# A change to a kernel

A Trainium2 kernel in raw Bass. Each change is traced through the code before it is run; then its result is given, and at the end why.

## The kernel

This version passes the check below. Parts that the changes do not touch are left out, as marked.

~~~python
from contextlib import ExitStack
import concourse.bass as bass
from concourse import mybir
F32 = mybir.dt.float32
BF16 = mybir.dt.bfloat16
I32 = mybir.dt.int32
ALU = mybir.AluOpType
ACT = mybir.ActivationFunctionType
AX = mybir.AxisListType
P = 128
EPS = 1e-5
NEG_BIG = -1.0e38
CH = 16
# ... lines 14 to 20 left out
BLK = 256
# ... lines 22 to 26 left out
    def __init__(self, x, src, gat_W, w1, w2):
        self.N, self.D = x.shape
        self.E = src.shape[0]
        self.H = gat_W.shape[1]
        self.HD = gat_W.shape[2]
        self.NT = -(-self.N // P)
        self.TAIL = self.N - (self.NT - 1) * P
        self.NX1, self.F1 = w1.shape[0], w1.shape[2]
        self.NX2, self.F2 = w2.shape[0], w2.shape[2]
        self.CAP = -(-5 * self.N // (4 * self.NX2))
        self.CT = -(-self.CAP // P)
        self.HW = self.HD + 1
        self.W = self.H * self.HW + 1
        self.G1 = (2 * self.N + self.NX1 * (TOK1 - 1)) // TOK1
        self.G2 = self.NX2 * -(-self.CAP // TOK2)
        self.ROWS = self.NT * P
        self.BLOCKS = -(-self.E // BLK)
        self.BG = -(-(self.BLOCKS + 1) // P)
        self.PARTS = -(-self.E // P)
        self.PG = -(-self.PARTS // P)
        self.BATCH = -(-(self.BLOCKS + self.NT) // STEPS)
        self.SG = -(-(self.BATCH * STEPS + STEPS) // P)
        self.SUPER = 2 * -(-(self.PARTS + self.N) // (2 * P))
        assert self.ROWS > self.N and self.PG * P <= self.BG * P * (BLK // P)
        assert self.NT == GROUP * GROUP
        self.G1 += self.G1 % 2
        self.G2 += self.G2 % 2
        assert self.D == 2 * P and self.NT % GROUP == 0
class Core:
    def __init__(self, nc, ctx):
        self.nc, self.ctx = nc, ctx
        self.used = []
    def sem(self, name):
        self.used.append(self.nc.alloc_semaphore(name))
        return self.used[-1]
# ... lines 62 to 65 left out
    def sems(self, name, n):
        return [self.sem(f"{name}_{j}") for j in range(n)]
    def sb(self, ctx, name, shape, dt=F32):
        return ctx.enter_context(self.nc.sbuf_tensor(name, shape, dt))
    def ps(self, ctx, name, shape, dt=F32):
        return ctx.enter_context(self.nc.psum_tensor(name, shape, dt))
    def dram(self, name, shape, dt=F32):
        return self.nc.dram_tensor(name, shape, dt, kind="Internal").ap()
class Chain:
    def __init__(self, eng, sem, start=0):
        self.eng, self.sem, self.n = eng, sem, start
    def mark(self, ins):
        ins.then_inc(self.sem, 1)
        self.n = self.n + 1
    def link(self, ins):
        self.mark(ins)
        self.eng.wait_ge(self.sem, self.n)
# ... lines 83 to 85 left out
    def __init__(self, nc, engine, row, depth, lag, top):
        self.nc, self.engine, self.row, self.depth, self.lag, self.top = nc, engine, row, depth, lag, top
        self.at = {}
# ... lines 89 to 97 left out
def staged(eng, steps, stages, depth, tables=()):
    def tick(i, j):
        for s, stage in stages:
            back, slot = (0, j - s) if j >= s else (1, j - s + depth)
            if not isinstance(i, int):
                stage(i - back, slot, i * depth + (j - s), False)
            elif 0 <= i * depth + j - s < steps:
                stage(i - back, slot, i * depth + j - s, i == back)
    def fetch(i):
        for table in tables:
            table.fetch(i)
    rounds = steps // depth
    for i in range(2):
        fetch(i)
        for j in range(depth):
            tick(i, j)
    with eng.Fori(2, rounds) as i:
        fetch(i)
        for j in range(depth):
            tick(i, j)
    if any(lag for lag, _ in stages):
        fetch(rounds)
    for j in range(max(lag for lag, _ in stages)):
        tick(rounds, j)
# ... lines 122 to 125 left out
def setup(k, S, ins, C):
    nc = k.nc
    ld = k.sem("weights_loaded")
# ... lines 129 to 131 left out
    with ExitStack() as ctx:
# ... lines 133 to 138 left out
        pt = k.ps(ctx, "wfb_ps", [P, 4, P])
        block = ctx.enter_context(nc.Block())
        def row(v):
# ... lines 142 to 198 left out
def project_nodes(k, S, C, tag, x_res, rhs, n_out, out_sb, xn_all=None, load_x=None, affine=None, zeroed=(), xn_rows=None):
# ... lines 200 to 206 left out
    tp = k.sem(f"{tag}_rows_transposed")
# ... lines 208 to 213 left out
    with ExitStack() as ctx:
# ... lines 215 to 220 left out
        xn = k.sb(ctx, f"{tag}_xn", [P, GROUP, S.D])
        xT = k.sb(ctx, f"{tag}_xT", [P, GROUP, 2, P])
        pt = k.ps(ctx, f"{tag}_pt", [P, 2, 512])
# ... lines 224 to 228 left out
        def _(sp):
            if load_x is not None:
                sp.wait_ge(xl, 1)
                full, tail = rows_of(load_x, S)
                for g in range(S.NT // GROUP):
                    hi = min((g + 1) * GROUP, S.NT - 1)
# ... lines 235 to 330 left out
                def transpose(j):
                    pe.wait_ge(ln, g * ops + (head + (j + 1) * per_row))
                    if j >= 2:
                        pe.wait_ge(tc, g * GROUP + (j - 1))
                    for c in range(2):
                        last = pe.transpose(pt[:, j % 2, c * P:(c + 1) * P], xn[:, j, c * P:(c + 1) * P],
                                            C.ident[:, :])
                    last.then_inc(tp, 1)
# ... lines 339 to 354 left out
def store_gat_tables(k, S, C, pr, T):
# ... lines 356 to 358 left out
    with ExitStack() as ctx:
        rest = k.sb(ctx, "terms_rest", [P, S.NT, S.H])
        block = ctx.enter_context(nc.Block())
        @block.sync
        def _(sp):
            sp.wait_ge(ca, 3)
            for i in range(S.NT // GROUP):
                a, b = i * GROUP, (i + 1) * GROUP
                sp.dma_start(T.h[a * P:b * P, :].rearrange("(i p) d -> p i d", p=P), pr[:, a:b, 0:S.W]).then_inc(st, 16)
# ... lines 368 to 379 left out
def edge_lists(k, S, ins, T):
    nc = k.nc
    BG = S.BG
    full = S.E // (BLK * P)
    rest = S.BLOCKS - 1 - full * P
    tail = S.E - (S.BLOCKS - 1) * BLK
    assert full == BG - 1 and 0 < rest < P - 1 and 0 < tail < BLK
    pd = k.sem("edge_pads_written")
    ld = k.sem("edge_lists_loaded")
    ch = k.sem("edge_lists_chain")
    st = k.sem("edge_lists_stored")
    with ExitStack() as ctx:
# ... lines 392 to 400 left out
        hi = k.sb(ctx, "src_hi", [P, BG * BLK], BF16)
        lo = k.sb(ctx, "src_lo", [P, BG * BLK], BF16)
        block = ctx.enter_context(nc.Block())
        src, dst = ins["src"], ins["dst"]
        at = full * P * BLK
# ... lines 406 to 409 left out
        def _(pool):
            pool.memset(si[:, full, :], FAR_SRC).then_inc(pd, 1)
            pool.memset(di[:, full, :], FAR_DST).then_inc(pd, 1)
            pool.memset(di[0:1, 0, 0:1], -1).then_inc(pd, 1)
# ... lines 414 to 427 left out
        def _(sp):
            sp.wait_ge(pd, 3)
            for out, data in loads:
                sp.dma_start(out, data, allow_slow_non_contiguous=True).then_inc(ld, 16)
# ... lines 432 to 441 left out
            for n, out, data in stores:
                sp.wait_ge(ch, n)
                sp.dma_start(out, data).then_inc(st, 16)
            sp.wait_ge(st, 16 * len(stores))
        @block.vector
        def _(dve):
# ... lines 448 to 450 left out
            dve.wait_ge(pd, 3)
            dve.wait_ge(ld, 16 * len(loads))
# ... lines 453 to 461 left out
            c.mark(dve.scalar_tensor_tensor(out=flat(low), in0=flat(hi_i), scalar=-float(P), in1=flat(si),
                                            op0=ALU.mult, op1=ALU.add))
            c.mark(dve.scalar_tensor_tensor(out=val[:, :, :], in0=di[:, :, own], scalar=float(S.NT), in1=hi_i[:, :, :],
# ... lines 465 to 515 stand in the diff
    zr = k.sem("zeros_written")
    ch = k.sem("tables_chain")
    io = k.sem("tables_iota")
    rr = k.sem("step_rows_counted")
    bp = k.sem("step_rows_spread")
    bs = k.sem("step_blocks_ready")
# ... lines 522 to 528 left out
    bi = k.sem("unit_parts_ready")
    ub = k.sem("unit_first_spread")
    ws = k.sem("step_windows_stored")
    sg = k.sems("step_rows_gathered", SG)
    sd = k.sem("step_rows_local")
    sv = k.sem("step_rows_stored")
# ... lines 535 to 545 stand in the diff
        e0 = k.sb(ctx, "block_first_window", [1, NB], I32)
        e1 = k.sb(ctx, "block_last_window", [1, NB], I32)
        gf = k.sb(ctx, "window_first", [1, NB])
        gl_f = k.sb(ctx, "window_last", [1, NB])
        row = k.sb(ctx, "step_count_rows", [1, 2, NB])
# ... lines 551 to 558 left out
        sb = k.sb(ctx, "step_block", [P, SG])
# ... lines 560 to 568 left out
        pc = k.sb(ctx, "part_units_summed", [P, PG])
        pl = k.sb(ctx, "part_places", [P, PG], I32)
# ... lines 571 to 602 stand in the diff
            pieces = []
            if lo:
                pieces.append((out[0:1, lo:PG], bass.AP(tensor=dst.tensor, offset=first + lo * P, ap=[[PG * P, 1], [P, PG - lo], [1, 1]])[:, :, 0]))
                pieces.append((out[1:rows, :], bass.AP(tensor=dst.tensor, offset=first + PG * P, ap=[[PG * P, rows - 1], [P, PG], [1, 1]])[:, :, 0]))
# ... lines 607 to 616 left out
        def _(sp):
            ends = dst[0:(NB - 1) * BLK].rearrange("(a b e) -> a b e", a=1, e=BLK)
            last = dst[(NB - 1) * BLK:S.E].rearrange("(a e) -> a e", a=1)
            sp.dma_start(d0[:, 0:NB - 1], ends[:, :, 0], allow_slow_non_contiguous=True).then_inc(ld, 16)
            sp.dma_start(d1[:, 0:NB - 1], ends[:, :, BLK - 1], allow_slow_non_contiguous=True).then_inc(ld, 16)
            sp.dma_start(d0[:, NB - 1:NB], last[:, 0:1]).then_inc(ld, 16)
            sp.dma_start(d1[:, NB - 1:NB], last[:, S.E - (NB - 1) * BLK - 1:]).then_inc(ld, 16)
            sp.wait_ge(pd, 1)
            for out, data in part_loads:
# ... lines 626 to 632 stand in the diff
            sp.wait_ge(us, 16 * PG)
            sp.dma_start(us_r[:, :, :], T.steps[0:NQ * P, :].rearrange("(s p) c -> p s c", p=P),
                         allow_slow_non_contiguous=True).then_inc(ur, 16)
            for j in range(SG):
# ... lines 637 to 643 left out
                                 allow_slow_non_contiguous=True).then_inc(sv, 16)
                sp.wait_ge(xc, j + 1)
# ... lines 646 to 658 stand in the diff
            pool.memset(pe_i[:, 1, :], 1).then_inc(io, 1)
            pool.memset(pe_i[:, 2, :], 0).then_inc(io, 1)
            pool.wait_ge(io, 3)
            pool.memset(pe_i[0:1, 2, 0:1], -1).then_inc(pd, 1)
# ... lines 663 to 665 left out
            for j in range(PG):
                pool.indirect_dma_start(
                    out=T.steps[:, :], out_offset=bass.IndirectOffsetOnAxis(ap=pl[:, j:j + 1], axis=0),
                    in_=pv[:, j, :], in_offset=None).then_inc(us, 16)
            pool.wait_ge(bs, 1)
            for j in range(SG):
# ... lines 672 to 684 stand in the diff
            dve.memset(zero[:, :], 0.0).then_inc(zr, 1)
            c.mark(dve.memset(zrow[:, :], 0.0))
            c.mark(dve.memset(row[:, :, :], 0.0))
# ... lines 688 to 692 left out
            dve.wait_ge(pd, 1)
# ... lines 694 to 699 left out
            dve.nop(nofuse=True).then_inc(ut, 1)
            dve.wait_ge(ld, 64)
# ... lines 702 to 711 left out
            dve.nop(nofuse=True).then_inc(rr, 1)
# ... lines 713 to 715 left out
            dve.nop(nofuse=True).then_inc(ui, 1)
# ... lines 717 to 726 left out
            c.link(dve.tensor_tensor(sw[:, :], kn[:, 0:SG], ss[:, :], ALU.subtract))
            c.link(dve.tensor_scalar(sw[:, :], sw[:, :], float(S.NT - 1), None, ALU.min))
# ... lines 729 to 742 stand in the diff
                                              pg[:, A_COL:A_COL + 2 * NQ].rearrange("p (s c) -> p c s", c=2)[:, a, :], 0.0,
# ... lines 744 to 761 stand in the diff
            c.link(dve.tensor_scalar(w_i[:, :], w_i[:, :], P.bit_length() - 1, None, ALU.arith_shift_right))
            c.mark(dve.tensor_copy(C.swin[:, :], w_i[0:1, :]))
# ... lines 764 to 767 left out
        def _(pe):
# ... lines 769 to 775 left out
            for j in range(SG):
                pe.wait_ge(sg[j], 16)
                if j >= 1:
                    pe.wait_ge(xc, j)
# ... lines 780 to 813 stand in the diff
    NB = S.BATCH
    RING = 4
    FEATS = W - 1
# ... lines 817 to 824 left out
    li = k.sems("gat_sources_loaded", RING)
    lg = k.sems("gat_flags_loaded", RING)
    lt = k.sems("gat_targets_loaded", 2)
    ga = k.sems("gat_rows_gathered", RING)
# ... lines 829 to 833 left out
    vr = k.sem("gat_dst_terms_read")
# ... lines 835 to 838 left out
    cs = k.sem("gat_tile_carries_ready")
# ... lines 840 to 850 left out
    with ExitStack() as ctx:
# ... lines 852 to 885 left out
        def until(eng, sem, value):
            if not isinstance(value, int) or value > 0:
                eng.wait_ge(sem, value)
# ... lines 889 to 902 left out
        def _(sp):
            sp.dma_start(tab[:, :], T.window.rearrange("(b k) -> b k", b=1)).then_inc(wt, 16)
            def turn(n):
                sp.wait_ge(ot, n + 1)
                sp.nop(nofuse=True)
                until(sp, oc, n)
                sp.nop(nofuse=True)
                sp.dma_start_transpose(ob[:, :, :], oT[:, :, :].rearrange("p t e -> p (t e)")).then_inc(tr, 16)
            def slot(n, i, a):
# ... lines 912 to 918 left out
                sp.dma_start(idx[:, b, :], T.idx[bass.ds(n, 1), :, :].rearrange("a p t -> p (a t)")).then_inc(li[b], 16)
# ... lines 920 to 925 left out
                sp.dma_start(lst[:, b, :, :], T.least[:, bass.ds(n * TILES, TILES)].partition_broadcast(H)).then_inc(lg[b], 16)
# ... lines 927 to 933 left out
        def _(pool):
            pool.iota(sel_i[:, :], pattern=[[H, TILES]], base=0, channel_multiplier=-1).then_inc(io, 1)
            def slot(n, i, a):
# ... lines 937 to 942 left out
                for t in range(TILES):
                    pool.indirect_dma_start(
                        out=g[:, b, t, :], out_offset=None, in_=T.h[:, :],
                        in_offset=bass.IndirectOffsetOnAxis(ap=idx[:, b, t:t + 1], axis=0)).then_inc(ga[b], 16)
            rounds(pool, slot, 0)
        @block.scalar
        def _(act):
# ... lines 950 to 970 left out
            def onehots(n, a):
                b = a % RING
                if a >= RING:
                    act.wait_ge(sc, n * STEPS - STEPS * (RING - 1))
                act.wait_ge(tr, n * 16 + 16)
                nc.scalar.copy(o[:, b, :, :], ob[:, :, :]).then_inc(oc, 1)
# ... lines 977 to 1117 left out
        def _(pe):
# ... lines 1119 to 1122 left out
            def factors(j, a):
# ... lines 1124 to 1127 left out
                first = o[0:1, a % RING, 0, :]
# ... lines 1129 to 1197 left out
def gat_finish(k, S, C, acc, x_res, x_dram):
    nc = k.nc
    NT, H, HD, HW, D = S.NT, S.H, S.HD, S.HW, S.D
    NG = NT // GROUP
# ... lines 1202 to 1211 left out
        last = NG - 1
# ... lines 1213 to 1251 left out
        for at in range(0, flat.shape[1], ZCOLS):
# ... lines 1253 to 1256 left out
def gnn_split(k, S, C, T, z, x_res, zb3):
    nc = k.nc
    NG, W = S.NT // GROUP, S.D
# ... lines 1260 to 1300 left out
            def rest(out, data, n, g):
                dve.wait_ge(pc, 3 * g + n)
                dve.tensor_tensor(out[:, :, 0:P], data[:, :, 0:P], zf3[:, g % 2, :, n - 1, :], ALU.subtract)
                return dve.tensor_tensor(out[:, :, P:2 * P], data[:, :, P:2 * P], zb3[:, at(g), n - 1, :], ALU.subtract)
# ... lines 1305 to 1334 left out
def gnn_dense(k, S, C, T, z, x_res, zb3, acc):
    nc = k.nc
    NT, NQ, NC = S.NT, S.SUPER, CHUNKS
# ... lines 1338 to 1342 left out
    HITS = 2
    PAIRS = CHUNK * DUO // HITS
# ... lines 1345 to 1361 left out
    with ExitStack() as ctx:
# ... lines 1363 to 1375 left out
        py = k.ps(ctx, "back_ps", [P, 512])
# ... lines 1377 to 1396 left out
            def load(q):
                if q >= SLOTS:
                    sp.wait_ge(oh, NC // DUO * (q - SLOTS + 1))
                sp.dma_start(ct[:, q % SLOTS, :, :].rearrange("p a u -> p (a u)"), T.codes[q, :, :])\
                  .then_inc(cl[q % SLOTS], 16)
            def turn(q):
                sp.wait_ge(ae, NC * (q + 1))
                if q:
                    sp.wait_ge(te, 16 * q)
                if q >= SLOTS:
                    sp.wait_ge(yf, PARTS * ((q - SLOTS) // 2 + 1))
                sp.dma_start_transpose(AV[:, q % SLOTS, :].rearrange("p (h n) -> p h n", h=NT),
                                       AT[:, q % 2, :, :].rearrange("p h v -> p (h v)")).then_inc(te, 16)
# ... lines 1410 to 1416 left out
        def _(pool):
            pool.iota(i2_i[:, :], pattern=[[1, 2 * P]], base=0, channel_multiplier=0).then_inc(io, 1)
            for s in range(NQ):
# ... lines 1420 to 1422 left out
                pool.indirect_dma_start(
                    out=zfv[:, s % SLOTS, :], out_offset=None, in_=T.zf3[:, :],
                    in_offset=bass.IndirectOffsetOnAxis(ap=C.vnode[:, s:s + 1], axis=0)).then_inc(zg[r % 2], 16)
        @block.vector
        def _(dve):
# ... lines 1428 to 1433 left out
            def onehots(q, r, k, c):
                n = c // DUO % SLOTS
                if c == 0:
                    dve.wait_ge(cl[k % SLOTS], r * 16 + 16)
                until(dve, bu, q * NC + (c + DUO - DUO * SLOTS))
                at = slice(CHUNK * c, CHUNK * (c + DUO))
                for out, w, a in ((ol, P, 1), (oj, NT, 0)):
                    shape = [P, PAIRS, w, HITS]
                    last = dve.tensor_tensor(out[:, n, :, :, :],
                                             ct[:, k % SLOTS, a, at].rearrange("p (u t) -> p u t", t=HITS).unsqueeze(2)
                                             .to_broadcast(shape),
                                             io_b[:, 0:w, :].unsqueeze(1).to_broadcast(shape), ALU.is_equal)
                last.then_inc(oh, 1)
# ... lines 1447 to 1466 left out
            def sums(q, k, c):
                if c == 1 and 2 <= k <= NQ + 1:
                    add_back(q, k)
                if c % 2 and c <= 2 * HALF - 1 and 3 <= k <= NQ + 2:
                    add_front(q, k, c)
                if c == 2 * HALF and 1 <= k <= NQ:
                    sum_back(q, k)
# ... lines 1474 to 1496 left out
        def _(pe):
# ... lines 1498 to 1525 left out
            def front(q, r, k, c):
# ... lines 1527 to 1529 left out
                chunk, first = front_at(k, c)
# ... lines 1531 to 1549 left out
def gnn_finish(k, S, C, T, z, acc, x_res):
    nc = k.nc
    NT = S.NT
    PER = 4
    parts = [(a, min(a + PER, NT)) for a in range(0, NT, PER)]
    xl = k.sems("residual_loaded", NT // GROUP)
    tp = k.sem("front_turned")
# ... lines 1557 to 1559 left out
    with ExitStack() as ctx:
        yfT = z[:, :, :].rearrange("p n d -> p (n d)")[:, NT * P:2 * NT * P]
        y = k.sb(ctx, "front_scaled_sb", [P, 2, PER, P])
        pt = k.ps(ctx, "front_turn_ps", [P, 2, PER, P])
# ... lines 1564 to 1579 left out
        def _(dve):
            for n, (a, b) in enumerate(parts):
                shape = [P, b - a, P]
# ... lines 1583 to 1602 left out
def route(k, S, C, tag, tok, logits, bias, choices, n_exp, capacity, src_of, dst_of, weight, gtab):
    nc = k.nc
    NT, X = S.NT, n_exp
    groups = S.G1 if capacity is None else S.G2
# ... lines 1607 to 1615 left out
    RING = 4
    with ExitStack() as ctx:
# ... lines 1618 to 1636 left out
        gc = k.sb(ctx, f"{tag}_gcmp", [P, groups, X])
        gw = k.sb(ctx, f"{tag}_gw", [P, groups])
        sl_i = k.sb(ctx, f"{tag}_slot_int", [P, NT], I32)
        hi = k.sb(ctx, f"{tag}_slot_tile", [P, choices, NT])
        lo = k.sb(ctx, f"{tag}_slot_lane", [P, choices, NT])
# ... lines 1642 to 1649 left out
        pt = k.ps(ctx, f"{tag}_total_ps", [P, 512])
# ... lines 1651 to 1657 left out
        def _(dve):
# ... lines 1659 to 1670 left out
            if choices == 2:
# ... lines 1672 to 1678 left out
                dve.nop(nofuse=True).then_inc(ex, 1)
# ... lines 1680 to 1684 left out
            else:
                c.link(tt(pv[:, :, :], lg[:, :, :], wide(mx[:, 0, :]), ALU.subtract))
                dve.nop(nofuse=True).then_inc(ex, 1)
# ... lines 1688 to 1696 left out
            dve.nop(nofuse=True).then_inc(mr, 1)
# ... lines 1698 to 1747 left out
            dve.wait_ge(ou, choices * NT)
# ... lines 1749 to 1766 left out
        def _(pe):
# ... lines 1768 to 1770 left out
            pe.matmul(pt[:, 0:NT * X], C.ones[:, :], flat, start=True, stop=True).then_inc(rk, 1)
            for m in range(choices * NT):
# ... lines 1773 to 1779 stand in the diff
    D = S.D
    wl = k.sems(f"{tag}_weights_loaded", 2)
    xl = k.sems(f"{tag}_rows_loaded", 2)
    tp = k.sem(f"{tag}_rows_turned")
# ... lines 1784 to 1788 left out
    ys = k.sems(f"{tag}_out_stored", 2)
    with ExitStack() as ctx:
# ... lines 1791 to 1795 left out
        xT = k.sb(ctx, f"{tag}_rows_T", [P, 2, 2, tok])
        hT = k.sb(ctx, f"{tag}_hidden", [P, FC, tok])
        yo = k.sb(ctx, f"{tag}_out_rows", [P, 2, Q, D])
# ... lines 1799 to 1804 stand in the diff
            def load(i, b, t, first):
                e = expert_of(sp, t)
                if not first:
                    sp.wait_ge(yc, (t - 1) * Q)
                    sp.nop(nofuse=True)
                sp.dma_start(w1s[:, b, :, :], w1[bass.ds(e, 1), :, :].rearrange("a (c p) f -> p (a c) f", p=P)).then_inc(wl[b], 16)
# ... lines 1811 to 1817 stand in the diff
                if t >= 2:
                    pool.wait_ge(tp, 2 * (t - 1))
                for q in range(Q):
                    pool.indirect_dma_start(
                        out=xr[:, t % 2, q, :], out_offset=None, in_=xn[:, :],
                        in_offset=bass.IndirectOffsetOnAxis(ap=src_of[:, t * Q + q:t * Q + q + 1], axis=0)).then_inc(xl[t % 2], 16)
            def put(t):
                pool.wait_ge(yc, (t + 1) * Q)
                for q in range(Q):
                    pool.indirect_dma_start(
                        out=y[:, :], out_offset=bass.IndirectOffsetOnAxis(ap=dst_of[:, t * Q + q:t * Q + q + 1], axis=0),
                        in_=yo[:, t % 2, q, :], in_offset=None).then_inc(ys[t % 2], 16)
# ... lines 1830 to 1835 stand in the diff
                pool.wait_ge(ys[b], 16 * Q * (groups // 2))
        @block.tensor
        def _(pe):
            def turn(i, b, t, first):
                pe.wait_ge(xl[b], i * (16 * Q) + 16 * Q)
                if not (first and b == 0):
                    pe.wait_ge(tc, t * 2)
                for c in range(2):
                    for q in range(Q):
                        last = pe.transpose(px[:, c, q * P:(q + 1) * P], xr[:, b, q, c * P:(c + 1) * P], C.ident[:, :])
                    last.then_inc(tp, 1)
            def hidden(i, b, t, first):
# ... lines 1848 to 1856 left out
            def outs(i, b, t, first):
                pe.wait_ge(hc, t * FC + FC)
                for q in range(Q):
                    if not (first and b == 0 and q < 2):
                        pe.wait_ge(yc, t * Q + (q - 1))
                    for f in range(FC):
# ... lines 1863 to 1869 stand in the diff
                for f in range(FC):
                    act.wait_ge(hp, t * FC + (f + 1))
# ... lines 1872 to 1878 stand in the diff
                for c in range(2):
                    dve.wait_ge(tp, t * 2 + (c + 1))
                    if not first:
                        dve.wait_ge(hp, (t - 1) * FC)
                    dve.tensor_copy(xT[:, b, c, :], px[:, c, 0:tok]).then_inc(tc, 1)
            def outs(i, b, t, first):
                if not first:
                    dve.wait_ge(ys[b], i * (16 * Q))
# ... lines 1887 to 1893 stand in the diff
    parts = NT // GROUP
    gt = k.sems(f"{tag}_rows_taken", parts)
# ... lines 1896 to 1899 left out
    with ExitStack() as ctx:
# ... lines 1901 to 1906 left out
        def load(eng):
            for g in range(parts):
                for n in range(choices):
                    own = rows[n * S.ROWS:(n + 1) * S.ROWS, :].rearrange("(i p) d -> p i d", p=P)
                    at = slice(g * GROUP, (g + 1) * GROUP)
                    eng.dma_start(y[:, n, at, :], own[:, at, :]).then_inc(gt[g], 16)
        @block.vector
        def _(dve):
            c = Chain(dve, ch)
            shape = [P, GROUP, D]
            if guard:
                c.link(dve.memset(lim[:, :], 0.0))
            for g in range(parts):
                at = slice(g * GROUP, (g + 1) * GROUP)
                for n in range(choices):
                    dve.wait_ge(wd, g * choices + n + 1)
# ... lines 1923 to 1929 left out
                    ins = dve.tensor_tensor(x_res[:, at, :], x_res[:, at, :], v, ALU.add)
                    if n == choices - 1:
                        ins.then_inc(dn, 1)
# ... lines 1933 to 1935 left out
        def _(act):
            for g in range(parts):
                act.wait_ge(gt[g], 16 * choices)
# ... lines 1939 to 1966 left out
def gnn_moe_kernel(nc, ins, out):
    S = Shapes(ins["x"], ins["src"], ins["L0_gnn_W"], ins["L0_ffn_W1"], ins["L1_ffn_w1"])
    NT, D, H = S.NT, S.D, S.H
    with ExitStack() as top:
        k = Core(nc, top)
        C, T = Namespace(), Namespace()
        C.ident = k.sb(top, "ident", [P, P])
        C.ones = k.sb(top, "ones", [P, P])
        C.iota = k.sb(top, "iota", [P, P])
        C.upper = k.sb(top, "upper", [P, P])
        C.lower = k.sb(top, "lower", [P, P])
        C.wiota = k.sb(top, "wiota", [P, NT])
        C.eps = k.sb(top, "eps", [P, 1])
        C.one = k.sb(top, "one", [P, 1])
        C.waug = k.sb(top, "w_aug", [P, 2, D + 2 * H])
        C.wfb = k.sb(top, "w_fb", [P, 2, D])
        C.wr = k.sb(top, "w_router", [P, 2, S.NX1])
        C.wg = k.sb(top, "w_gate", [P, 2, S.NX2])
        C.br = k.sb(top, "b_router", [P, S.NX1])
        C.bg = k.sb(top, "b_gate", [P, S.NX2])
        C.gat_bias = k.sb(top, "gat_bias", [P, D])
        C.gnn_bias = k.sb(top, "gnn_bias", [P, D])
        C.gamma = k.sb(top, "gamma", [P, D])
        C.beta = k.sb(top, "beta", [P, D])
        C.in_deg = k.sb(top, "in_deg", [P, NT])
        C.out_deg = k.sb(top, "out_deg", [P, NT])
# ... lines 1993 to 1998 stand in the diff
        T.zf3 = k.dram("zf_piece_rows", [NT * P, 3 * P], BF16)
        T.gnn = k.dram("gnn_part_rows", [S.BG * P * SUB, 2 * P])
        T.gat = k.dram("gat_block_rows", [S.BG * P, 4 * BLK])
        T.idx = k.dram("gat_batch_sources", [S.SG * P // STEPS, P, TILES], I32)
        T.local = k.dram("gat_step_targets", [S.SG * P, BLK], BF16)
        T.flags = k.dram("gat_tile_flags", [S.SG * P * SUB, 2 * P])
        T.least = k.dram("gat_tile_least", [2, S.SG * P * SUB])
        T.window = k.dram("gat_step_windows", [S.SG * P], I32)
        T.hi = k.dram("source_his", [P, S.BG * BLK], BF16)
        T.lo = k.dram("source_los", [P, S.BG * BLK], BF16)
        T.steps = k.dram("unit_steps", [(S.SUPER + 1) * P, 2])
        T.codes = k.dram("unit_codes", [S.SUPER, P, 2 * P], BF16)
        T.xn = k.dram("normal_rows", [S.ROWS, D])
        T.y1 = k.dram("moe1_rows_out", [2 * S.ROWS + S.G1 * TOK1, D])
        T.y2 = k.dram("moe2_rows_out", [S.ROWS + S.G2 * TOK2, D])
# ... lines 2014 to 2020 left out
        with ExitStack() as gat:
            C.adst = k.sb(gat, "a_dst_pieces", [P, NT, 3 * H], BF16)
            with ExitStack() as ctx:
                x0 = k.sb(ctx, "x_in", [P, NT, D])
                pr = k.sb(ctx, "gat_products", [P, NT, D + 2 * H])
                project_nodes(k, S, C, "gat", x0, C.waug, D + 2 * H, pr, load_x=ins["x"], zeroed=[T.y1[0:2 * S.ROWS, :], T.y2[0:S.ROWS, :]])
                store_gat_tables(k, S, C, pr, T)
# ... lines 2028 to 2034 stand in the diff
                weight = k.sb(ctx, f"{tag}_weight", [P, choices, NT])
                gtab = k.sb(ctx, f"{tag}_group_expert", [1, groups], I32)
                with ExitStack() as inner:
                    xn = k.sb(inner, f"{tag}_xn_all", [P, NT, D])
                    logits = k.sb(inner, f"{tag}_raw_logits", [P, NT, X])
                    project_nodes(k, S, C, tag, x_res, rhs, X, logits, xn_all=xn, affine=affine, xn_rows=T.xn)
                    route(k, S, C, tag, tok, logits, bias, choices, X, capacity, src_of, dst_of, weight, gtab)
                per = groups // X
                if capacity is None:
                    def expert_of(eng, t):
                        return eng.value_load(gtab[0:1, bass.ds(t, 1)], min_val=0, max_val=X - 1)
                else:
# ... lines 2047 to 2056 stand in the diff
            project_nodes(k, S, C, "gnn", x_res, C.wfb, D, z)
            gnn_split(k, S, C, T, z, x_res, zb3)
            acc = k.sb(ctx, "back_acc", [P, NT + 1, P])
            gnn_dense(k, S, C, T, z, x_res, zb3, acc)
# ... lines 2061 to 2067 stand in the diff
        "L1_ffn_b2"]
def kernel(**inputs):
    import numpy as np
# ... lines 2071 to 2073 left out
    arrays, ins = {}, {}
    for name in _INS:
        a = np.ascontiguousarray(inputs[name])
        arrays["in_" + name] = a
        ins[name] = nc.dram_tensor("in_" + name, a.shape, mybir.dt.from_np(a.dtype), kind="ExternalInput").ap()
    shape = inputs["x"].shape
# ... lines 2080 to 2083 left out
~~~

## The check

Each version is built for the chip and then run in the instruction-level simulator with its race detector on. The run must end, and the outputs must be finite and agree with the reference within bounds. A version can fail by a data race, a semaphore race, a deadlock, NaN or inf, wrong values, a read of memory that it has not written, or a refusal by the build. The simulator fills memory that was never written with NaN and refuses most reads of bytes that still belong to an earlier tile. The race detector takes semaphore waits and drains, with what follows from them, as order. Queue order serves between TensorE's matmuls and transposes, except in the row-tile case below; on another engine it does not order a compute instruction's write after an earlier compute instruction's read, whatever the distance. It also counts as data races, when nothing orders them, two engines on one PSUM bank and 32-partition quadrant, reads included; two matmuls from different row tiles of one tiling mode into one bank and quadrant; and two Pool instructions in which different Q7 cores both read or both write the same 16 partitions, the cores being counted from each operand's start partition. A wait on an engine's compute instruction covers its earlier compute instructions. Most reads of SBUF or PSUM bytes last written under another tensor's name are refused, padding included.

## Change 1, to the kernel above

~~~diff
--- before.py
+++ after.py
@@ -465,51 +465,119 @@
                                             op0=ALU.mult, op1=ALU.add))
             dve.tensor_scalar(flat(fs), flat(fs), NEG_BIG, None, ALU.mult)
             c.mark(dve.tensor_scalar(flat(fe), flat(fe), NEG_BIG, None, ALU.mult))
-class SourceCount:
-    def __init__(self, k, S, C, T, ctx, out):
-        self.S, self.C, self.T, self.out = S, C, T, out
+class DenseTables:
+    def __init__(self, k, S, C, T, ctx):
+        self.nc, self.S, self.C, self.T = k.nc, S, C, T
         self.steps = S.BG * BLK // CH
+        self.extra = 3
+        assert self.steps == 2 * S.G1 and S.SUPER == S.G1 + 2 * self.extra
         self.ld = k.sem("count_lists_loaded")
         self.tb = k.sem("count_table_ready")
         self.co = k.sem("count_onehots_ready")
         self.cu = k.sem("count_onehots_used")
+        self.rg = k.sems("part_rows_gathered", 2)
+        self.cr = k.sem("codes_local")
+        self.tp = k.sem("codes_turned")
+        self.tc = k.sem("codes_copied")
+        self.cs = k.sems("codes_stored", 2)
         self.hi = k.sb(ctx, "count_hi", [P, S.BG * BLK], BF16)
         self.lo = k.sb(ctx, "count_lo", [P, S.BG * BLK], BF16)
         self.io = k.sb(ctx, "count_iota", [P, P, 2], BF16)
         self.ohl = k.sb(ctx, "count_onehot_lo", [P, 2, CH // 2, P, 2], BF16)
         self.ohh = k.sb(ctx, "count_onehot_hi", [P, 2, CH // 2, S.NT, 2], BF16)
-    def load(self, eng):
-        eng.dma_start(self.hi[:, :], self.T.hi[:, :]).then_inc(self.ld, 16)
-        eng.dma_start(self.lo[:, :], self.T.lo[:, :]).then_inc(self.ld, 16)
+        self.vr = k.sb(ctx, "part_rows", [P, 2, 2, P])
+        self.row = k.sb(ctx, "codes_out", [P, 2, 2 * P], BF16)
+        self.pd = k.ps(ctx, "source_counts_ps", [P, 512])
+        self.pt = k.ps(ctx, "codes_ps", [P, 512])
+    def codes_of(self, i, b, t):
+        if isinstance(t, int):
+            return [(n, n % 2, n // 2) for n in (range(3 * t, 3 * t + 3) if t < self.extra else [t + 2 * self.extra])]
+        return [(t + 2 * self.extra, b, i + self.extra)]
+    def load(self, sp):
+        sp.dma_start(self.hi[:, :], self.T.hi[:, :]).then_inc(self.ld, 16)
+        sp.dma_start(self.lo[:, :], self.T.lo[:, :]).then_inc(self.ld, 16)
+    def store(self, sp):
+        def stage(i, b, t, first):
+            for n, m, r in self.codes_of(i, b, t):
+                sp.wait_ge(self.tc, n + 1)
+                sp.nop(nofuse=True)
+                sp.dma_start(self.T.codes[bass.ds(n, 1), :, :].rearrange("a p c -> p (a c)"), self.row[:, m, :])\
+                  .then_inc(self.cs[m], 16)
+        return stage
+    def stored(self, sp):
+        for m in range(2):
+            sp.wait_ge(self.cs[m], 16 * (self.S.SUPER // 2))
+    def gather(self, pool, t):
+        for n, m, r in self.codes_of(0, 0, t):
+            if n >= 2:
+                pool.wait_ge(self.tp, n - 1)
+            pool.indirect_dma_start(
+                out=self.vr[:, m, :, :].rearrange("p a e -> p (a e)"), out_offset=None, in_=self.T.gnn[:, :],
+                in_offset=bass.IndirectOffsetOnAxis(ap=self.C.vpart[:, n:n + 1], axis=0)).then_inc(self.rg[m], 16)
     def table(self, dve):
         dve.tensor_copy(self.io[:, :, :], self.C.iota[:, :].unsqueeze(2).to_broadcast([P, P, 2])).then_inc(self.tb, 1)
         dve.wait_ge(self.tb, 1)
         dve.wait_ge(self.ld, 32)
-    def onehots(self, dve, t):
-        if t >= 2:
-            dve.wait_ge(self.cu, t - 1)
-        at = slice(t * CH, (t + 1) * CH)
+    def onehots(self, dve, n, j):
+        if not isinstance(n, int) or n >= 2:
+            dve.wait_ge(self.cu, n - 1)
         for out, data, w in ((self.ohl, self.lo, P), (self.ohh, self.hi, self.S.NT)):
             shape = [P, CH // 2, w, 2]
-            last = dve.tensor_tensor(out[:, t % 2, :, :, :],
-                                     data[:, at].rearrange("p (u t) -> p u t", t=2).unsqueeze(2).to_broadcast(shape),
+            last = dve.tensor_tensor(out[:, j, :, :, :],
+                                     data[:, bass.ds(n * CH, CH)].rearrange("p (u t) -> p u t", t=2).unsqueeze(2).to_broadcast(shape),
                                      self.io[:, 0:w, :].unsqueeze(1).to_broadcast(shape), ALU.is_equal)
         last.then_inc(self.co, 1)
-    def sums(self, pe, pd, t):
-        pe.wait_ge(self.co, t + 1)
-        for j in range(CH):
-            last = pe.matmul(pd, self.ohl[:, t % 2, j // 2, :, j % 2], self.ohh[:, t % 2, j // 2, :, j % 2],
-                             start=t == 0 and j == 0, stop=t == self.steps - 1 and j == CH - 1)
+    def compare(self, dve):
+        def stage(i, b, t, first):
+            if not isinstance(t, int) or t >= 1:
+                for j in range(2):
+                    self.onehots(dve, t * 2 + (j - 2), j)
+            for n, m, r in self.codes_of(i, b, t):
+                dve.wait_ge(self.rg[m], r * 16 + 16)
+                dve.tensor_scalar(self.vr[:, m, 0, :], self.vr[:, m, 0, :], self.C.vcode[:, bass.ds(n, 1)], None,
+                                  ALU.subtract).then_inc(self.cr, 1)
+        return stage
+    def sums(self, pe, n, j):
+        pe.wait_ge(self.co, n + 1)
+        for c in range(CH):
+            last = pe.matmul(self.pd[:, 0:self.S.NT], self.ohl[:, j, c // 2, :, c % 2], self.ohh[:, j, c // 2, :, c % 2],
+                             start=isinstance(n, int) and n == 0 and c == 0,
+                             stop=isinstance(n, int) and n == self.steps - 1 and c == CH - 1)
         last.then_inc(self.cu, 1)
-    def keep(self, dve, pd):
+    def turn(self, pe):
+        def stage(i, b, t, first):
+            if not isinstance(t, int) or t >= 1:
+                for j in range(2):
+                    self.sums(pe, t * 2 + (j - 2), j)
+            for n, m, r in self.codes_of(i, b, t):
+                pe.wait_ge(self.cr, n + 1)
+                if not isinstance(n, int) or n >= 1:
+                    pe.wait_ge(self.tc, n)
+                for a in range(2):
+                    last = pe.transpose(self.pt[:, a * P:(a + 1) * P], self.vr[:, m, a, :], self.C.ident[:, :])
+                last.then_inc(self.tp, 1)
+        return stage
+    def copy(self, act):
+        def stage(i, b, t, first):
+            for n, m, r in self.codes_of(i, b, t):
+                act.wait_ge(self.tp, n + 1)
+                if not isinstance(n, int) or n >= 2:
+                    act.wait_ge(self.cs[m], r * 16)
+                self.nc.scalar.copy(self.row[:, m, :], self.pt[:, 0:2 * P]).then_inc(self.tc, 1)
+        return stage
+    def rest(self, dve, pe):
+        for eng, step in ((dve, self.onehots), (pe, self.sums)):
+            if eng is not None:
+                for j in range(2):
+                    step(eng, self.steps - 2 + j, j)
+    def keep(self, dve):
         dve.wait_ge(self.cu, self.steps)
-        return dve.tensor_scalar(self.out[:, :], pd, 1.0, None, ALU.add)
+        dve.tensor_scalar(self.C.in_deg[:, :], self.pd[:, 0:self.S.NT], 1.0, None, ALU.add)
 def edge_tables(k, S, C, ins, T):
     nc = k.nc
     NB, NQ, SG = S.BLOCKS, S.SUPER, S.SG
     PB, PG, W = S.PARTS, S.PG, S.NT
     GS = P // STEPS
-    RING = 16
     ld = k.sem("block_ends_loaded")
     ul = k.sem("part_ends_loaded")
     pd = k.sem("part_pads_written")
@@ -535,11 +603,6 @@
     xp = k.sem("step_sources_turned")
     xc = k.sem("step_sources_copied")
     xs = k.sem("step_sources_stored")
-    rg = k.sems("part_rows_gathered", RING)
-    cr = k.sem("codes_local")
-    tp = k.sem("codes_turned")
-    tc = k.sem("codes_copied")
-    cs = k.sem("codes_stored")
     with ExitStack() as ctx:
         d0 = k.sb(ctx, "block_first", [1, NB], I32)
         d1 = k.sb(ctx, "block_last", [1, NB], I32)
@@ -571,32 +634,21 @@
         us_r = k.sb(ctx, "unit_steps_rows", [P, NQ, 2])
         uf = k.sb(ctx, "unit_column_sums", [P, 2, NQ + 1])
         ug = k.sb(ctx, "unit_sums", [P, 2, NQ])
-        bk_i = k.sb(ctx, "unit_part_int", [P, NQ], I32)
-        gc = k.sb(ctx, "unit_node_code", [P, NQ])
         w_i = k.sb(ctx, "super_window_int", [P, NQ], I32)
         w_f = k.sb(ctx, "super_window_f", [P, NQ])
         sr = k.sb(ctx, "step_rows", [P, SG, 4, SUB, P])
         sl = k.sb(ctx, "step_local", [P, SG, BLK], BF16)
         lm = k.sb(ctx, "step_least", [P, SG, 2, SUB])
         sx = k.sb(ctx, "step_sources", [P, SG, P, SUB], I32)
-        vr = k.sb(ctx, "part_rows", [P, RING, 2, P])
-        co = k.sb(ctx, "codes_out", [P, NQ, 2 * P], BF16)
-        count = SourceCount(k, S, C, T, ctx, C.in_deg)
         pw = k.ps(ctx, "step_rows_ps", [P, 4, 512])
         pg = k.ps(ctx, "unit_sums_ps", [P, 512])
         px = k.ps(ctx, "step_sources_ps", [P, SUB, P])
-        pt = k.ps(ctx, "codes_ps", [P, 2, 512])
         block = ctx.enter_context(nc.Block())
         dst = ins["dst"]
         half = -(-NB // 2)
         cuts = [(a, min(a + half, NB)) for a in (0, half)]
         A_OFF, A_SUM, A_COL, A_WIN = 0, 8, 8 + 2 * NQ, 8 + 4 * NQ
         assert A_WIN + NQ <= 512
-        early = 2 * SG
-        late = count.steps - early
-        def counted(m):
-            return range(2 * m, 2 * m + 2) if m < SG else \
-                range(early + (m - SG) * late // NQ, early + (m - SG + 1) * late // NQ)
         def ends_of(first, n, out):
             rows, rest = n // PG, n % PG
             lo = -(-max(-first, 0) // P)
@@ -626,7 +678,6 @@
                 sp.dma_start(out, data, allow_slow_non_contiguous=True).then_inc(ul, 16)
             sp.wait_ge(zr, 1)
             sp.dma_start(T.steps.rearrange("(p f) c -> p (f c)", p=P), zero[:, :]).then_inc(zd, 16)
-            count.load(sp)
             sp.wait_ge(bs, 1)
             sp.dma_start(T.window.rearrange("(j p) -> p j", p=P), sw_i[:, :],
                          allow_slow_non_contiguous=True).then_inc(ws, 16)
@@ -646,13 +697,9 @@
                 for m in range(GS):
                     sp.dma_start(T.idx[j * GS + m, :, :],
                                  sx[:, j, m * STEPS:(m + 1) * STEPS, :].rearrange("p k t -> p (k t)")).then_inc(xs, 16)
-            for s in range(NQ):
-                sp.wait_ge(tc, s + 1)
-                sp.dma_start(T.codes[s, :, :], co[:, s, :]).then_inc(cs, 16)
             sp.wait_ge(ws, 16)
             sp.wait_ge(sv, 16 * 5 * SG)
             sp.wait_ge(xs, 16 * GS * SG)
-            sp.wait_ge(cs, 16 * NQ)
         @block.gpsimd
         def _(pool):
             pool.memset(pe_i[:, 0, :], -5).then_inc(io, 1)
@@ -672,13 +719,6 @@
                 pool.indirect_dma_start(
                     out=sr[:, j, :, :, :].rearrange("p a t e -> p (a t e)"), out_offset=None, in_=T.gat[:, :],
                     in_offset=bass.IndirectOffsetOnAxis(ap=sb_i[:, j:j + 1], axis=0)).then_inc(sg[j], 16)
-            pool.wait_ge(bi, 1)
-            for s in range(NQ):
-                if s >= RING:
-                    pool.wait_ge(tp, s - RING + 1)
-                pool.indirect_dma_start(
-                    out=vr[:, s % RING, :, :].rearrange("p a e -> p (a e)"), out_offset=None, in_=T.gnn[:, :],
-                    in_offset=bass.IndirectOffsetOnAxis(ap=bk_i[:, s:s + 1], axis=0)).then_inc(rg[s % RING], 16)
         @block.vector
         def _(dve):
             c = Chain(dve, ch)
@@ -729,14 +769,11 @@
             c.mark(dve.tensor_copy(sw_i[:, :], sw[:, :]))
             c.link(dve.tensor_scalar(s0[:, :], sw[:, :], float(P), None, ALU.mult))
             dve.nop(nofuse=True).then_inc(bs, 1)
-            count.table(dve)
             for j in range(SG):
                 dve.wait_ge(sg[j], 16)
                 c.mark(dve.tensor_reduce(lm[:, j, :, :], sr[:, j, 2:4, :, :], AX.X, ALU.min))
                 dve.tensor_scalar(sl[:, j, :], sr[:, j, 1, :, :].rearrange("p t e -> p (t e)"), s0[:, j:j + 1], None,
                                   ALU.subtract).then_inc(sd, 1)
-                for t in counted(j):
-                    count.onehots(dve, t)
             dve.wait_ge(uc, 1)
             for a in range(2):
                 c.link(dve.tensor_tensor_scan(uf[:, a, 1:NQ + 1], zero[:, 0:NQ],
@@ -744,18 +781,11 @@
                                               ALU.add, ALU.add))
             c.link(dve.tensor_tensor(ug[:, :, :], pg[:, A_SUM:A_SUM + 2 * NQ].rearrange("p (s c) -> p c s", c=2),
                                      uf[:, :, 0:NQ], ALU.add))
-            c.link(dve.tensor_scalar(bk_i[:, :], ug[:, 0, :], 1.0, None, ALU.subtract))
+            c.mark(dve.tensor_scalar(C.vpart[:, :], ug[:, 0, :], 1.0, None, ALU.subtract))
             c.link(dve.tensor_tensor(ug[:, 1, :], kn[:, :], ug[:, 1, :], ALU.subtract))
             c.link(dve.tensor_scalar(ug[:, 1, :], ug[:, 1, :], float(S.ROWS - 1), None, ALU.min))
-            c.link(dve.tensor_scalar(gc[:, :], ug[:, 1, :], float(W), None, ALU.mult))
+            c.link(dve.tensor_scalar(C.vcode[:, :], ug[:, 1, :], float(W), None, ALU.mult))
             dve.nop(nofuse=True).then_inc(bi, 1)
-            for s in range(NQ):
-                dve.wait_ge(rg[s % RING], 16 * (s // RING + 1))
-                dve.tensor_scalar(vr[:, s % RING, 0, :], vr[:, s % RING, 0, :], gc[:, s:s + 1], None,
-                                  ALU.subtract).then_inc(cr, 1)
-                for t in counted(SG + s):
-                    count.onehots(dve, t)
-            c.mark(count.keep(dve, pw[:, 0, 0:S.NT]))
             dve.wait_ge(ub, 1)
             c.mark(dve.tensor_copy(C.vnode[:, :], ug[:, 1, :]))
             c.link(dve.tensor_copy(w_i[:, :], pg[:, A_WIN:A_WIN + NQ]))
@@ -780,34 +810,19 @@
                 for t in range(SUB):
                     last = pe.transpose(px[:, t, :], sr[:, j, 0, t, :], C.ident[:, :])
                 last.then_inc(xp, 1)
-                if j == 0:
-                    pe.wait_ge(bs, 1)
-                for t in counted(j):
-                    count.sums(pe, pw[:, 0, 0:S.NT], t)
             pe.wait_ge(ur, 16)
             steps = us_r[:, :, :].rearrange("p s c -> p (s c)")
             pe.wait_ge(ui, 1)
             pe.matmul(pg[:, A_SUM:A_SUM + 2 * NQ], C.upper[:, :], steps, start=True, stop=False)
             pe.matmul(pg[:, A_SUM:A_SUM + 2 * NQ], C.ident[:, :], steps, start=False, stop=True)
             pe.matmul(pg[:, A_COL:A_COL + 2 * NQ], C.ones[:, :], steps, start=True, stop=True).then_inc(uc, 1)
-            for s in range(NQ):
-                pe.wait_ge(cr, s + 1)
-                if s >= 2:
-                    pe.wait_ge(tc, s - 1)
-                for a in range(2):
-                    last = pe.transpose(pt[:, s % 2, a * P:(a + 1) * P], vr[:, s % RING, a, :], C.ident[:, :])
-                last.then_inc(tp, 1)
-                for t in counted(SG + s):
-                    count.sums(pe, pw[:, 0, 0:S.NT], t)
+            pe.wait_ge(bi, 1)
             pe.matmul(pg[:, A_WIN:A_WIN + NQ], C.ones[0:1, :], ug[0:1, 1, :], start=True, stop=True).then_inc(ub, 1)
         @block.scalar
         def _(act):
             for j in range(SG):
                 act.wait_ge(xp, j + 1)
                 nc.scalar.copy(sx[:, j, :, :].rearrange("p k t -> p t k"), px[:, :, :]).then_inc(xc, 1)
-            for s in range(NQ):
-                act.wait_ge(tp, s + 1)
-                nc.scalar.copy(co[:, s, :], pt[:, s % 2, 0:2 * P]).then_inc(tc, 1)
 def gat_edges(k, S, C, T, acc):
     nc = k.nc
     H, HD, HW, W, NT = S.H, S.HD, S.HW, S.W, S.NT
@@ -1773,7 +1788,7 @@
                 pe.wait_ge(oh, m + 1)
                 pe.matmul(pi[:, :], ol[:, m % RING, :], ot[:, m % RING, :], start=m == 0,
                           stop=m == choices * NT - 1).then_inc(ou, 1)
-def experts(k, S, C, tag, tok, groups, F, func, xn, y, src_of, dst_of, w1, b1, w2, b2, expert_of):
+def experts(k, S, C, tag, tok, groups, F, func, xn, y, src_of, dst_of, w1, b1, w2, b2, expert_of, tables):
     nc = k.nc
     FC = F // P
     Q = tok // P
@@ -1799,6 +1814,7 @@
         px = k.ps(ctx, f"{tag}_turn_ps", [P, 2, 512])
         ph = k.ps(ctx, f"{tag}_hidden_ps", [P, 2, 512])
         py = k.ps(ctx, f"{tag}_out_ps", [P, 2, 512])
+        side = DenseTables(k, S, C, tables, ctx) if tables is not None else None
         block = ctx.enter_context(nc.Block())
         @block.sync
         def _(sp):
@@ -1811,7 +1827,12 @@
                 sp.dma_start(b1s[:, b, :], b1[bass.ds(e, 1), :].rearrange("a (p c) -> p (a c)", p=P)).then_inc(wl[b], 16)
                 sp.dma_start(w2s[:, b, :, :], w2[bass.ds(e, 1), :, :].rearrange("a (p c) d -> p (a c) d", p=P)).then_inc(wl[b], 16)
                 sp.dma_start(b2s[:, b, :], b2[bass.ds(e, 1), :].rearrange("a d -> (a d)").partition_broadcast(P)).then_inc(wl[b], 16)
-            staged(sp, groups, [(0, load)], 2)
+            if side is None:
+                staged(sp, groups, [(0, load)], 2)
+            else:
+                side.load(sp)
+                staged(sp, groups, [(0, load), (2, side.store(sp))], 2)
+                side.stored(sp)
         @block.gpsimd
         def _(pool):
             def take(t):
@@ -1830,6 +1851,8 @@
             for t in range(groups + 2):
                 if t < groups:
                     take(t)
+                if side is not None and 1 <= t <= groups:
+                    side.gather(pool, t - 1)
                 if t >= 2:
                     put(t - 2)
             for b in range(2):
@@ -1863,7 +1886,11 @@
                         last = pe.matmul(py[:, q % 2, 0:D], hT[:, f, q * P:(q + 1) * P], w2s[:, b, f, :],
                                          start=f == 0, stop=f == FC - 1)
                     last.then_inc(yp, 1)
-            staged(pe, groups, [(1, hidden), (0, turn), (1, outs)], 2)
+            if side is None:
+                staged(pe, groups, [(1, hidden), (0, turn), (1, outs)], 2)
+            else:
+                staged(pe, groups, [(1, hidden), (0, turn), (1, outs), (1, side.turn(pe))], 2)
+                side.rest(None, pe)
         @block.scalar
         def _(act):
             def hidden(i, b, t, first):
@@ -1872,7 +1899,10 @@
                     if f == 0 and not (first and b == 0):
                         act.wait_ge(yp, t * Q)
                     nc.scalar.activation(hT[:, f, :], ph[:, f % 2, 0:tok], func, bias=b1s[:, b, f:f + 1]).then_inc(hc, 1)
-            staged(act, groups, [(0, hidden)], 2)
+            if side is None:
+                staged(act, groups, [(0, hidden)], 2)
+            else:
+                staged(act, groups, [(1, side.copy(act)), (0, hidden)], 2)
         @block.vector
         def _(dve):
             def turned(i, b, t, first):
@@ -1887,7 +1917,13 @@
                 for q in range(Q):
                     dve.wait_ge(yp, t * Q + (q + 1))
                     dve.tensor_tensor(yo[:, b, q, :], py[:, q % 2, 0:D], b2s[:, b, :], ALU.add).then_inc(yc, 1)
-            staged(dve, groups, [(0, turned), (1, outs)], 2)
+            if side is None:
+                staged(dve, groups, [(0, turned), (1, outs)], 2)
+            else:
+                side.table(dve)
+                staged(dve, groups, [(0, turned), (1, outs), (0, side.compare(dve))], 2)
+                side.rest(dve, None)
+                side.keep(dve)
 def combine(k, S, tag, choices, weight, rows, x_res, guard, out):
     nc = k.nc
     NT, D = S.NT, S.D
@@ -1993,6 +2029,8 @@
         C.dinv = k.sb(top, "inv_root_degrees", [P, 2, NT])
         C.vnode = k.sb(top, "vrow_nodes", [P, S.SUPER], I32)
         C.vlocal = k.sb(top, "vrow_local", [P, S.SUPER])
+        C.vpart = k.sb(top, "vrow_part", [P, S.SUPER], I32)
+        C.vcode = k.sb(top, "vrow_node_code", [P, S.SUPER])
         C.swin = k.sb(top, "super_window", [1, S.SUPER], I32)
         T.h = k.dram("h_rows", [NT * P, S.W])
         T.x = k.dram("residual_rows", [NT * P, D])
@@ -2028,7 +2066,7 @@
             gat_edges(k, S, C, T, acc)
         gat_finish(k, S, C, acc, x_res, ins["x"])
         k.recycle()
-        def moe(tag, tok, rhs, bias, choices, X, capacity, affine, groups, F, func, y, w, guard, store):
+        def moe(tag, tok, rhs, bias, choices, X, capacity, affine, groups, F, func, y, w, guard, store, tables):
             with ExitStack() as ctx:
                 src_of = k.sb(ctx, f"{tag}_slot_source", [P, groups * tok // P], I32)
                 dst_of = k.sb(ctx, f"{tag}_slot_target", [P, groups * tok // P], I32)
@@ -2047,10 +2085,10 @@
                     def expert_of(eng, t):
                         assert per == 2
                         return t // 2
-                experts(k, S, C, tag, tok, groups, F, func, T.xn, y, src_of, dst_of, *w, expert_of)
+                experts(k, S, C, tag, tok, groups, F, func, T.xn, y, src_of, dst_of, *w, expert_of, tables)
                 combine(k, S, tag, choices, weight, y, x_res, guard, store)
         moe("moe1", TOK1, C.wr, C.br, 2, S.NX1, None, (C.gamma, C.beta), S.G1, S.F1, ACT.Gelu, T.y1,
-            (ins["L0_ffn_W1"], ins["L0_ffn_b1"], ins["L0_ffn_W2"], ins["L0_ffn_b2"]), False, None)
+            (ins["L0_ffn_W1"], ins["L0_ffn_b1"], ins["L0_ffn_W2"], ins["L0_ffn_b2"]), False, None, T)
         with ExitStack() as ctx:
             z = k.sb(ctx, "gnn_z", [P, NT, D])
             zb3 = k.sb(ctx, "zb_pieces", [P, NT, 3, P], BF16)
@@ -2061,7 +2099,7 @@
             gnn_finish(k, S, C, T, z, acc, x_res)
         k.recycle()
         moe("moe2", TOK2, C.wg, C.bg, 1, S.NX2, S.CAP, None, S.G2, S.F2, ACT.Relu, T.y2,
-            (ins["L1_ffn_w1"], ins["L1_ffn_b1"], ins["L1_ffn_w2"], ins["L1_ffn_b2"]), True, out)
+            (ins["L1_ffn_w1"], ins["L1_ffn_b1"], ins["L1_ffn_w2"], ins["L1_ffn_b2"]), True, out, None)
 _INS = ["x", "src", "dst", "L0_gnn_W", "L0_gnn_att_src", "L0_gnn_att_dst", "L0_gnn_bias", "L0_ffn_gamma",
         "L0_ffn_beta", "L0_ffn_Wr", "L0_ffn_br", "L0_ffn_W1", "L0_ffn_b1", "L0_ffn_W2", "L0_ffn_b2", "L1_gnn_W_f",
         "L1_gnn_W_b", "L1_gnn_bias_param", "L1_ffn_gate_w", "L1_ffn_gate_b", "L1_ffn_w1", "L1_ffn_b1", "L1_ffn_w2",
~~~

### Trace

1. The diff, hunk by hunk.
 - `SourceCount` becomes `DenseTables`. It adds semaphores `rg[2]`, `cr`, `tp`, `tc`, `cs[2]`, the SBUF tensors `vr` (2 slots) and `row` (2 slots), and PSUM `pd` and `pt`. Its stages are store, gather, compare, turn and copy, plus `rest` and `keep`.
 - `edge_tables` loses the count work and the codes work: `vr`, `co`, `bk_i`, `gc`, `pt` and their semaphores. `C.vpart` and `C.vcode` take over from `bk_i` and `gc`.
 - On PE, `pe.wait_ge(bi, 1)` now stands before the `A_WIN` matmul.
 - `experts` gets `tables`, builds `side`, and adds side stages on all five queues.
 - The top level adds `C.vpart` and `C.vcode`. `moe1` passes `T` and `moe2` passes None.

2. PSUM in `experts`. `px`, `ph` and `py` are each `[P, 2, 512]` fp32, so 6 banks. `pd` and `pt` take one bank each. The total is 8 of 8, which fits. `pd` has its own bank, so the `start` of the side's first matmul clears no bits of another group.

3. `edge_tables`: does the `A_WIN` matmul collide with the DVE reads of `pg`? DVE reads `A_COL` in the scan and `A_SUM` in the add, each through `c.link`. It then marks `vpart`, links three more operations and increments `bi`. PE waits for `bi`, and DVE reads `pg` again only after `dve.wait_ge(ub, 1)`. The bank is never shared in time. The write of `ug[:, 1, :]` that the matmul reads is linked before `bi`. Closed.
 The removed `c.mark(count.keep(...))` drops one count from `ch` after all the `lm` marks. `Chain` counts in Python, so later links follow. Waits by other engines on later `ch` values would be in lines left out.

4. New names. `C.vpart` and `C.vcode` live at the top level and are written in `edge_tables` before `bi`. They are read in `moe1`, in a later block. `T.gnn`, `T.hi` and `T.lo` are DRAM tensors of the earlier edge phase. `T.codes` is read in `gnn_dense`, after `moe1`. The lines where `in_deg` is consumed are left out.

5. The schedule `staged(…, steps, stages, 2)`. A stage with lag s is called with t = 2i + j - s. Trips i = 0, 1 are Python integers. `eng.Fori(2, rounds)` gives a register i, and the tail is an integer again.
 - Lag 0: integers t = 0..3, register t from 4.
 - Lag 1: i = 1, j = 1 gives t = 2, so integers are t = 0..2 and register t starts at 3 (i = 2, j = 0, back 1, slot 1).
 - Lag 2: i = 0 gives t = -2, -1, which are skipped. i = 1 gives t = 0, 1. Register t starts at i = 2, j = 0, which is t = 2.

6. `codes_of` against that. For integer t < 3 it gives three codes: t = 0: 0,1,2; t = 1: 3,4,5; t = 2: 6,7,8. For integer t >= 3 it gives n = t + 6. For a register t it gives always the single `(t + 2 * self.extra, b, i + self.extra)`.
 The slot arithmetic at lag 1, t = 3: n = 9, b = 1, r = 1 + 3 = 4 = 9 // 2. That agrees. At lag 0, t = 4: n = 10, b = 0, r = 2 + 3 = 5. That agrees too.
 Compare (lag 0) and turn and copy (lag 1) therefore cover 0..8 in integers and go on from 9 or later. `gather` uses a Python loop and covers everything.

7. Does the store stage, `(2, side.store(sp))`, cover every code as well? Integers t = 0, 1 store n = 0..5. The first register trip has t = 2, slot 0, i - back = 1. That yields only n = 8, m = 0, r = 4. Codes 6 and 7 are produced by copy but no SP instruction stores them. The second tick has t = 3 and n = 9. The tail, `tick(rounds, 0)` and `tick(rounds, 1)`, has the last two t, each with one code. Nothing returns to 6 and 7.
 Does the loop run at all? `self.steps == 2 * S.G1` with `steps` = 16 * BG gives G1 = 8 * BG, so at least 8, and `rounds` is at least 4. The register trips exist.

8. The waits on `cs`. ACT copy waits `act.wait_ge(self.cs[m], r * 16)`:
 - n = 6: `cs[0]` >= 48, stores 0, 2, 4 give 48. Passes.
 - n = 7: `cs[1]` >= 48, stores 1, 3, 5 give 48. Passes.
 - n = 8: `cs[0]` >= 64. A fourth store into slot 0 is needed, and it should be n = 6.
 The next slot-0 store SP issues is n = 8, behind `sp.wait_ge(self.tc, n + 1)` = `tc` >= 9. `tc` counts one per copy, in n order, and stands at 8 after n = 7. The ninth increment is the copy of n = 8, which itself waits for `cs[0]` >= 64. ACT waits for SP and SP for ACT. No other instruction increments `cs[0]` or `tc`.

9. Does anything else free it? The `load` stage of SP does not touch `cs`. ACT issues in order, so `hidden` behind the copy stalls, and PE `side.turn` for n = 9 waits `tc` >= 9. Pool `put` then starves of `yc`. Without the ACT wait, `stored` would still fail: it wants `16 * (SUPER // 2)` on each of `cs[0]` and `cs[1]`, and each would be 16 short.

10. First ticks, for a stall or a race met earlier. DVE compare(0) handles n = 0, 1, 2. Gather n = 2 waits side `tp` >= 1, which comes from PE `side.turn(0)` after `outs(0)`. PE `outs(0)` waits `yc` only from q = 2 on, and DVE `outs(0)` comes after compare(0). With Q = 2 this runs; with Q > 2 it would itself be a cycle. `TOK1` is in lines left out. Either way the outcome is of the same kind.

11. Races on the side buffers before that point. Pool rewrites `vr[m]` after `tp` >= n - 1, which is the transpose of n - 2. DVE waits `rg[m]` at r*16 + 16, and the next gather into that slot is held by `tp`, so the two DMAs sharing a semaphore are not in flight together. PE rewrites `pt` after `tc` >= n. ACT rewrites `row[:, m]` after `cs[m]` >= r * 16. `ohl` and `ohh` slots are reused after `cu` >= n - 1, and `cu` is signalled by the last matmul of a batch; the Trainium skill, "TensorE: Matmul & The Clock Gate", says matmuls complete in program order. `keep` waits `cu` = `steps`. All close.

12. Space. `ohl` is 2 * 8 * 128 * 2 * 2 = 8192 bytes per partition and `vr` is 2048. The size of `experts` cannot be formed, since its weight tensors and shapes are left out. A refusal by the build stays possible but is not shown.

13. Weighing. The lag of 2 in the store stage makes t = 2 a register trip, while `codes_of` needs an integer to give three codes. Codes 6 and 7 are never stored, and the copy of code 8 and the store of code 8 then wait on each other. This holds on every schedule and is met before any wrong table could be read. The forecast is a deadlock.

Verdict before the run: it deadlocks (chance of passing: 3 in 100).

### Result

The version deadlocked.

~~~text
DeadlockException: Deadlock detected!
simulate(): machine quiescent with 14 timeline(s) still parked — deadlock:
  Core 0: ACT waits for SP, SP waits for ACT.
  The program has branches, so an instruction said to be still to come may never run.
  Core 0: ACT is stuck at I-7783 (TensorCopy, kernel.py:566): codes_stored_0 (Sem137) is 48 and must be >= 64. SP I-6143 (DMACopy, kernel.py:504) would add 16, but comes 2 instructions after I-6136, where SP is stuck; 1 more instruction would add to it.
  Core 0: SP is stuck at I-6136 (EventSemaphore, just before kernel.py:504): codes_copied (Sem136) is 8 and must be >= 9. ACT I-7783 (TensorCopy, kernel.py:566) would add 1, but ACT is stuck at it; 3 more instructions would add to it.
  Core 0: PE is stuck at I-7463 (Matmult, kernel.py:1877): moe1_hidden_ready (Sem123) is 12 and must be >= 13. ACT I-7786 (Activation, kernel.py:1901) would add 1, but comes 2 instructions after I-7783, where ACT is stuck; 11 more instructions would add to it.
  Core 0: DVE is stuck at I-29187 (FusedRegOps, just before kernel.py:1913): moe1_rows_turned (Sem120) is 8 and must be >= 9. PE I-7479 (Matmult, kernel.py:1868) would add 1, but comes 8 instructions after I-7463, where PE is stuck; 3 more instructions would add to it.
  Core 0: PL is stuck at I-63
~~~

## Trying a fix

Steps 7 and 8 found this fault: ACT's `codes_stored_0` at 48, needing 64, and SP's `codes_copied` at 8, needing 9, are that cycle. The message is cut in its PL line. Lag 1 makes `t == 2` an integer, as in `copy`.

~~~diff
--- before.py
+++ after.py
@@ -1832,5 +1832,5 @@
             else:
                 side.load(sp)
-                staged(sp, groups, [(0, load), (2, side.store(sp))], 2)
+                staged(sp, groups, [(0, load), (1, side.store(sp))], 2)
                 side.stored(sp)
         @block.gpsimd
~~~

Integer trips store 0 to 8; register trips begin at 9 in slot 1 with `r` 4, so `cs[0]` reaches 64 and both final counts hold. Each store now precedes the next `load`, but its copy needs only weights already requested, so no new cycle appears. No space changes. Likely risk: a second fault beyond the first register trips, which the run never reached. Chance of passing: 82 in 100.

The patched version passed the check.

The run confirms that lag 1 cures the fault: `store` now covers the codes that `copy` produces. The patched version was not run on a chip. It gives up one tick of slack between `copy` and `store`: SP now waits for the copies of t - 1, not of t - 2, before the `load` of t + 1. That no new cycle appears rested in part on the body of PE `hidden`, which is left out; the run bears it out.

## Why change 1 failed

The deciding rule comes from the code: over all its trips every stage must cover the same codes, however they fall on integer and register t. Before the change that held by construction: Pool, DVE, PE, ACT and SP each walked the codes with `for s in range(NQ)`, so all covered the same `s`. A chip would hang too, since the code leaves both semaphore waits unsatisfiable; not run there.

The trace in hindsight. Steps 7 and 8 decided it, and their cycle holds. The last sentence of step 8 is too wide: the message counts one more instruction that would add to `cs[0]` and three more that would add to `tc`, but they come behind the two stuck waits on SP and ACT. The failing run settles the doubt in step 10: it passed the first ticks, so the possible cycle there with Q > 2 did not occur. It settles step 12 as well, since the program was built and there was space. Step 9 is confirmed in that `hidden` stalls behind the copy, but PE stops in its own `hidden`, before it reaches the side turn of code 9. Steps 3, 4, 10 and 12 rested in part on left-out lines and said so; the pass of the patched version shows no second fault behind them, nor behind the buffer reuse of step 11.

To carry over. When a helper chooses its work by `isinstance(t, int)` in a pipeline whose stages have different lags, list for each lag which t are integers and which are registers, and check that every stage covers the same items.
